# A change to a kernel

A Trainium2 kernel in raw Bass. Each change is traced through the code before it is run; then its result is given, and at the end why.

## The inputs

The reference program's inputs, by name, type and shape:

~~~text
x: float32 [50000, 256]
src: int32 [50000]
dst: int32 [50000]
edge_type_2: int32 [50000]
L0_gnn_W_rel: float32 [2, 256, 256]
L0_gnn_b_rel: float32 [2, 256]
L0_gnn_W_ih: float32 [1024, 256]
L0_gnn_b_ih: float32 [1024]
L0_gnn_b_hh: float32 [1024]
L0_gnn_W1: float32 [128, 256]
L0_gnn_b1: float32 [128]
L0_gnn_W2: float32 [128, 128]
L0_gnn_b2: float32 [128]
L0_gnn_W3: float32 [256, 128]
L0_gnn_b3: float32 [256]
~~~

## The kernel

This version passes the check below. Parts that the changes do not touch are left out, as marked.

~~~python
import concourse.bass as bass
from concourse import mybir
from contextlib import ExitStack
F32 = mybir.dt.float32
F16 = mybir.dt.float16
I32 = mybir.dt.int32
ALU = mybir.AluOpType
ACT = mybir.ActivationFunctionType
P = 128
D = 256
KH = D // P
NODES = 50000
# ... lines 13 to 15 left out
BLOCKS = 4
ROWS = 125
COLS = EDGES // BLOCKS // ROWS
PAIR = 2 * P
BLOCK_PAIRS = (ROWS * COLS + 2 * (PAIR - 1)) // PAIR
BLOCK_TILES = 2 * BLOCK_PAIRS
BLOCK_SLOTS = BLOCK_PAIRS * PAIR
PAIRS = BLOCKS * BLOCK_PAIRS
TILES = 2 * PAIRS
# ... lines 25 to 27 left out
PARTS = 3
SRC_LOW, DST_LOW = 5, 10
DST_HIGH = NODES.bit_length() - DST_LOW
# ... lines 31 to 36 stand in the diff
AGG_PART = AGG_ROWS // P * D
# ... lines 38 to 44 stand in the diff
CHUNKS = 6
WEIGHT_LOADS = 14
CHUNK_ROWS = [0, 512, 768, 128, 640, 896]
# ... lines 48 to 59 stand in the diff
    def slot(self, ring):
        assert self.unroll % ring == 0
        return self.u % ring
    def turn(self, ring):
        return self.j * (self.unroll // ring) + self.u // ring
# ... lines 65 to 70 stand in the diff
    def within(self, count):
        return not isinstance(self.j, int) or 0 <= self.n < count
# ... lines 73 to 86 stand in the diff
        ctx.enter_context(nc.allow_non_contiguous_dma(reason="bias columns, once"))
        def sb(name, shape, dt=F32):
            return ctx.enter_context(nc.sbuf_tensor(name, shape, dt))
        def sem(name):
            return ctx.enter_context(nc.semaphore(name))
        bank = [ctx.enter_context(nc.psum_tensor(f"bank{i}", [P, 512], F32)) for i in range(8)]
        agg = nc.dram_tensor("agg", (AGG_ROWS, D), F32).ap()
        dst_rows = nc.dram_tensor("dst_rows", (TILES, P), F32).ap()
        iotaf = sb("iotaf", [P, P])
        part_id = sb("part_id", [P, 1])
        ident = sb("ident", [P, P])
        ones = sb("ones", [P, P])
        ones16 = sb("ones16", [P, PAIR], F16)
        earlier = sb("earlier", [P, SAME_BLOCKS, P], F16)
# ... lines 101 to 103 left out
        src_slot = sb("src_slot", [P, TILES], I32)
        dst_slot = sb("dst_slot", [P, TILES])
        pair_rel = sb("pair_rel", [1, PAIRS], I32)
        REL_W = KH * 2 * D
        relT = sb("relT", [P, NUM_REL * REL_W], F16)
        relT_v = relT[:, :].rearrange("p (r k s o) -> p r k s o", r=NUM_REL, k=KH, s=2)
        ihT = sb("ihT", [P, KH, 2, CHUNKS * P], F16)
        w1T = sb("w1T", [P, 2, KH * RH], F16)
        w2T = sb("w2T", [P, 2, RH], F16)
        w3T = sb("w3T", [P, 2, D], F16)
        brel_parts = sb("brel_parts", [P, NUM_REL * D], F16)
# ... lines 115 to 129 left out
        s_hi = sb("s_hi", [P, 2, KH * PAIR], F16)
        s_lo = sb("s_lo", [P, 2, KH * PAIR], F16)
        h_hi = sb("h_hi", [P, 2, KH * PAIR], F16)
        h_lo = sb("h_lo", [P, 2, KH * PAIR], F16)
        m_hi = sb("m_hi", [P, 4, 2 * D], F16)
        m_lo = sb("m_lo", [P, 4, 2 * D], F16)
        same = sb("same", [P, 2, SAME_BLOCKS, P], F16)
        same_before = sb("same_before", [P, 2, SAME_BLOCKS, P], F16)
        count_tmp = sb("count_tmp", [P, 2, SAME_BLOCKS, P], F16)
        before = sb("before", [P, 4, 2])
# ... lines 140 to 143 left out
        def tmp(name, shape, dt=F32):
            return prep_ctx.enter_context(nc.sbuf_tensor(name, shape, dt))
        upper = tmp("upper", [P, P])
        zeros = tmp("zeros", [P, ZERO_W])
        edge_i = tmp("edge_i", [ROWS, 3, BLOCKS, COLS], I32)
        rel_f = tmp("rel_f", [ROWS, BLOCKS, COLS])
        is_rel = tmp("is_rel", [ROWS, 2, BLOCKS, COLS])
        cum = tmp("cum", [ROWS, 2, BLOCKS, COLS])
        row_total = tmp("row_total", [ROWS, 2 * BLOCKS])
        prefix = tmp("prefix", [P, 4 * BLOCKS])
        slot_a = tmp("slot_a", [ROWS, BLOCKS, COLS])
        slot_b = tmp("slot_b", [ROWS, BLOCKS, COLS])
        slot_i = tmp("slot_i", [ROWS, BLOCKS, COLS], I32)
        tile_i = tmp("tile_i", [ROWS, BLOCKS, COLS], I32)
        tile16 = tmp("tile16", [ROWS, BLOCKS * COLS], F16)
        lane16 = tmp("lane16", [ROWS, BLOCKS * COLS], F16)
        parts_i = tmp("parts_i", [ROWS, PARTS, BLOCKS * COLS], I32)
        mixed_i = tmp("mixed_i", [ROWS, 2, BLOCKS * COLS], I32)
        dst_1 = tmp("dst_1", [ROWS, BLOCKS * COLS], I32)
# ... lines 163 to 171 stand in the diff
        dst_plus = tmp("dst_plus", [P, BLOCKS * BLOCK_TILES])
        dst_mark = tmp("dst_mark", [P, BLOCKS * BLOCK_TILES])
        dst_row_sb = tmp("dst_row_sb", [BLOCK_TILES, BLOCKS, P])
        rel_nat = tmp("rel_nat", [P, NUM_REL, KH, D])
        ih_nat = tmp("ih_nat", [P, CHUNKS, D])
        w1_nat = tmp("w1_nat", [P, D])
        w2_nat = tmp("w2_nat", [P, RH])
        w3_nat = tmp("w3_nat", [P, KH, RH])
        brel_row = tmp("brel_row", [2, NUM_REL * D])
        brel_hi = tmp("brel_hi", [2, NUM_REL * D], F16)
        prep_ctx.close()
        agg_in = sb("agg_in", [P, 2, UT, D])
        a_hi = sb("a_hi", [P, 2, KH, UNIT], F16)
        a_lo = sb("a_lo", [P, 2, KH, UNIT], F16)
# ... lines 186 to 191 left out
        hn_hi = sb("hn_hi", [P, 2, KH, UNIT], F16)
        hn_lo = sb("hn_lo", [P, 2, KH, UNIT], F16)
        x1 = sb("x1", [P, UNIT])
        x1_hi = sb("x1_hi", [P, UNIT], F16)
        x1_lo = sb("x1_lo", [P, UNIT], F16)
        x2 = sb("x2", [P, UNIT])
        x2_hi = sb("x2_hi", [P, UNIT], F16)
        x2_lo = sb("x2_lo", [P, UNIT], F16)
        y = sb("y", [P, 2, UT, D])
        edges_in = sem("edges_in")
# ... lines 202 to 208 stand in the diff
        prefix_read = sem("prefix_read")
        hot_is_ready = sem("hot_is_ready")
        iota_ready = sem("iota_ready")
        hot_ready = sem("hot_ready")
        hot_last_ready = sem("hot_last_ready")
        hot_used = sem("hot_used")
        block_placed = sem("block_placed")
        block_out = sem("block_out")
        pair_rel_ready = sem("pair_rel_ready")
        src_slots_ready = sem("src_slots_ready")
        dst_slots_ready = sem("dst_slots_ready")
# ... lines 220 to 225 stand in the diff
        w_lo = sem("w_lo")
        bias_ready = sem("bias_ready")
        src_loaded = [sem(f"src_loaded{i}") for i in range(8)]
# ... lines 229 to 240 left out
        s_hi_ready = sem("s_hi_ready")
        s_ready = sem("s_ready")
# ... lines 243 to 278 left out
        def weight_groups():
# ... lines 280 to 284 left out
            for k in range(KH):
                for part in range(2):
                    cs = range(part * CHUNKS // 2, (part + 1) * CHUNKS // 2)
                    cols = slice(part * half, (part + 1) * half)
# ... lines 289 to 294 left out
            return groups
        GROUPS = weight_groups()
        W_BANK = [bank[4 + g % 4] for g in range(len(GROUPS))]
# ... lines 298 to 309 stand in the diff
            return t[bass.ds(unit_rows(u), UNIT), :].rearrange("(p t) d -> p t d", t=UT)
        block = ctx.enter_context(nc.Block())
        @block.sync
        def _(sp):
            for i, t in enumerate((src, dst, rel)):
                sp.dma_start(edge_i[:, i, :, :], t.rearrange("(b p c) -> p b c", b=BLOCKS, c=COLS)).then_inc(edges_in, 16)
            for r in range(NUM_REL):
                sp.dma_start(rel_nat[:, r, :, :], w_rel[r, :, :].rearrange("(c p) i -> p c i", p=P)).then_inc(weights_in, 16)
            for c in range(CHUNKS // KH):
                row = CHUNK_ROWS[c]
                sp.dma_start(ih_nat[:, c::CHUNKS // KH, :],
                             w_ih[row:row + D, :].rearrange("(h p) i -> p h i", p=P)).then_inc(weights_in, 16)
            sp.dma_start(w1_nat[:, :], w1).then_inc(weights_in, 16)
            sp.dma_start(w2_nat[:, :], w2).then_inc(weights_in, 16)
            sp.dma_start(w3_nat[:, :, :], w3.rearrange("(c p) i -> p c i", p=P)).then_inc(weights_in, 16)
            sp.wait_ge(zero_tile, 1)
            sp.wait_ge(edges_in, 48)
# ... lines 327 to 347 stand in the diff
                    wait_from(sp, same_ready, (g.n - 1) * 2)
# ... lines 349 to 354 stand in the diff
                k = at + 2
                if k.within(UNITS):
                    wait_from(sp, a_turned, k.n - 1)
                    sp.dma_start(agg_in[:, k.slot(2), :, :], unit_view(agg, k.n)).then_inc(agg_loaded[k.slot(2)], 16)
                k = at - 3
                if k.within(UNITS):
                    sp.wait_ge(x_added[k.slot(2)], 16 * (k.turn(2) + 1))
                    if isinstance(k.n, int) and k.n == UNITS - 1:
                        sp.wait_ge(stored[(k - 1).slot(2)], 16 * ((k - 1).turn(2) + 1))
                    sp.dma_start(unit_view(out, k.n), y[:, k.slot(2), :, :]).then_inc(stored[k.slot(2)], 16)
            run_steps(sp, -2, last=UNITS + 3, step=node_step, **NODE_RUN)
            for s in range(2):
                sp.wait_ge(stored[s], 16 * len(range(s, UNITS, 2)))
        @block.gpsimd
        def _(pool):
# ... lines 370 to 380 left out
            def step(at):
                if not at.odd:
                    return
                k = at - 4
                if k.within(PAIRS):
# ... lines 386 to 392 stand in the diff
                    for t in range(QUAD):
                        e = k - 1 + t // 2
                        nc.gpsimd.indirect_dma_start(
                            out=agg[:, :],
                            out_offset=bass.IndirectOffsetOnAxis(ap=scatter_idx[:, e.slot(8), t % 2:t % 2 + 1], axis=0),
                            in_=summed[:, g.slot(4), t, :], in_offset=None, compute_op=ALU.add).then_inc(scattered, 16)
                for k in (at + 7, at + 8):
                    if k.within(PAIRS):
                        pool.wait_ge(src_loaded[k.slot(8)], 16 * (k.turn(8) + 1))
                        wait_from(pool, normed, k.n - 7)
                        pool.sem_inc(gathers_cleared, 1)
                        for t in range(2):
                            nc.gpsimd.indirect_dma_start(
                                out=xg[:, k.slot(8), t, :], out_offset=None, in_=x[:, :],
                                in_offset=bass.IndirectOffsetOnAxis(ap=src_ring[:, k.slot(8), t:t + 1], axis=0)
                            ).then_inc(gathered[k.slot(8)], 16)
            run_steps(pool, -8, last=PAIRS + 5, step=step, **EDGE_RUN)
            def node_step(at):
                k = at - 2
                if k.within(UNITS):
                    pool.wait_ge(y_ready, k.n + 1)
                    nc.gpsimd.dma_start(out=y[:, k.slot(2), :, :], in_=unit_view(x, k.n),
                                        accum_op=ALU.add).then_inc(x_added[k.slot(2)], 16)
            run_steps(pool, 2, last=UNITS + 2, step=node_step, **NODE_RUN)
        @block.scalar
        def _(act):
# ... lines 419 to 425 left out
            nc.scalar.copy(iota16[:, :, :], iotaf[0:ROWS, :].unsqueeze(2).to_broadcast([ROWS, P, BATCH])).then_inc(iota_ready, 1)
            for g, (_, targets) in enumerate(GROUPS):
                act.wait_ge(w_turned, g + 1)
                for lo, hi, to_hi, _, k in targets:
                    last = nc.scalar.copy(to_hi, part_view(W_BANK[g], lo, hi, k))
# ... lines 431 to 450 stand in the diff
                    g = k.quad
                    act.wait_ge(sum_done, g.n + 1)
                    wait_from(act, scattered, (g.n - 3) * 16 * QUAD)
                    for half in range(2):
                        nc.scalar.copy(summed[:, g.slot(4), half * 2:half * 2 + 2, :].rearrange("p t d -> p (t d)"),
                                       B_G[half][:, :]).then_inc(summed_ready, 1)
# ... lines 457 to 463 stand in the diff
                    for t in range(2):
                        blocks = same_span(2 * k.odd + t)
                        last = nc.scalar.activation(count_tmp[:, k.quad.slot(2), blocks, :],
                                                    same_before[:, k.quad.slot(2), blocks, :], ACT.Copy,
                                                    accum_out=before[:, k.slot(4), t:t + 1])
                    last.then_inc(before_ready, 1)
                k = at + 2
                if k.within(PAIRS):
                    act.wait_ge(var_ready, k.n + 1)
                    nc.scalar.activation(std[:, k.slot(2), :], mean_var[:, k.slot(4), :, 1], ACT.Sqrt,
                                         bias=eps[:, 0:1]).then_inc(std_ready, 1)
                k = at - 1
                if k.within(PAIRS):
                    act.wait_ge(h_done, k.n + 1)
                    nc.scalar.activation(h_hi[:, k.slot(2), :], B_H[k.slot(2)][:, :], ACT.Relu).then_inc(h_hi_ready, 1)
                k = at + 1
                if k.within(PAIRS):
                    act.wait_ge(shift_ready, k.n + 1)
                    for t in range(2):
# ... lines 483 to 488 stand in the diff
                    nc.scalar.activation(m_hi[:, k.slot(4), :], B_M[k.slot(2)][:, :], ACT.Relu).then_inc(m_hi_ready, 1)
            run_steps(act, -2, last=PAIRS + 5, step=step, **EDGE_RUN)
            def gate(k, c):
# ... lines 492 to 500 left out
            def node_step(at):
                if at.within(UNITS):
# ... lines 503 to 506 left out
                if k.within(UNITS):
                    act.wait_ge(x1_done, k.n + 1)
                    nc.scalar.activation(x1[:, :], N_X[:, :], ACT.Relu, bias=b1_col[:, 0:1]).then_inc(x1_f_ready, 1)
                if at.within(UNITS):
                    gate(at, 3)
                k = at + 1
                if k.within(UNITS):
# ... lines 514 to 516 left out
                if at.within(UNITS):
                    gate(at, 4)
                k = at - 1
                if k.within(UNITS):
                    act.wait_ge(x2_done, k.n + 1)
                    nc.scalar.activation(x2[:, :], N_X[:, :], ACT.Relu, bias=b2_col[:, 0:1]).then_inc(x2_f_ready, 1)
                if at.within(UNITS):
# ... lines 524 to 527 left out
        def _(dve):
            done = [0]
            def chained(ins):
                done[0] += 1
                ins.then_inc(prep, 1)
                dve.wait_ge(prep, done[0])
            nc.vector.memset(zeros[:, :], 0.0).then_inc(zero_tile, 1)
# ... lines 535 to 559 left out
            chained(nc.vector.tensor_scalar(mixed_i[:, 1, :], dst_1[:, :], DST_LOW, None, ALU.arith_shift_right))
            chained(nc.vector.tensor_tensor(parts_i[:, 1, :], mixed_i[:, 0, :], mixed_i[:, 1, :], ALU.add))
            dve.wait_ge(prefix_ready, 1)
            nc.vector.tensor_copy(prefix[:, :], bank[0][:, 0:4 * BLOCKS]).then_inc(prefix_read, 1)
            dve.wait_ge(prefix_read, 1)
            nc.vector.tensor_tensor(pair_rel[:, :].rearrange("p (b q) -> p b q", b=BLOCKS), pair_start[:, :, :],
                                    prefix[0:1, 2 * BLOCKS:3 * BLOCKS].unsqueeze(2).to_broadcast([1, BLOCKS, BLOCK_PAIRS]),
                                    ALU.is_ge).then_inc(pair_rel_ready, 1)
            for b in range(BLOCKS):
                nc.vector.tensor_scalar(slot_a[:, b, :], cum[:, 0, b, :], prefix[0:ROWS, b:b + 1],
                                        -1.0 - BLOCK_SLOTS, ALU.add, ALU.add)
                last = nc.vector.tensor_scalar(slot_b[:, b, :], cum[:, 1, b, :], prefix[0:ROWS, BLOCKS + b:BLOCKS + b + 1],
                                               -1.0, ALU.add, ALU.mult)
            chained(last)
            nc.vector.tensor_tensor(slot_a[:, :, :], slot_a[:, :, :], is_rel[:, 0, :, :], ALU.mult)
            chained(nc.vector.tensor_tensor(slot_b[:, :, :], slot_b[:, :, :], is_rel[:, 1, :, :], ALU.mult))
            chained(nc.vector.scalar_tensor_tensor(out=slot_i[:, :, :].rearrange("p b c -> p (b c)"),
                                                   in0=slot_a[:, :, :].rearrange("p b c -> p (b c)"),
                                                   scalar=float(BLOCK_SLOTS),
                                                   in1=slot_b[:, :, :].rearrange("p b c -> p (b c)"),
                                                   op0=ALU.add, op1=ALU.add))
            chained(nc.vector.tensor_scalar(tile_i[:, :, :], slot_i[:, :, :], 7, None, ALU.arith_shift_right))
            chained(nc.vector.tensor_copy(tile16[:, :], tile_i[:, :, :].rearrange("p b c -> p (b c)")))
            chained(nc.vector.tensor_scalar(tile_i[:, :, :], slot_i[:, :, :], P - 1, None, ALU.bitwise_and))
            nc.vector.tensor_copy(parts16[:, :, :], parts_i[:, 0:PARTS - 1, :])
            nc.vector.tensor_copy(last_part[:, :], parts_i[:, PARTS - 1, :])
            chained(nc.vector.tensor_copy(lane16[:, :], tile_i[:, :, :].rearrange("p b c -> p (b c)")))
            for g, (_, targets) in enumerate(GROUPS):
                dve.wait_ge(w_hi, g + 1)
                for lo, hi, to_hi, to_lo, k in targets:
                    last = nc.vector.tensor_tensor(to_lo, part_view(W_BANK[g], lo, hi, k), to_hi, ALU.subtract)
                last.then_inc(w_lo, 1)
            dve.wait_ge(weights_in, 16 * WEIGHT_LOADS)
            nc.vector.tensor_tensor(gate_b[:, :], bih_col[:, :], bhh_col[:, :], ALU.add)
            chained(nc.vector.tensor_copy(brel_hi[:, :], brel_row[:, :]))
            chained(nc.vector.tensor_tensor(brel_parts[0:2, :], brel_row[:, :], brel_hi[:, :], ALU.subtract))
# ... lines 596 to 644 stand in the diff
                    dve.wait_ge(stats_ready, k.n + 1)
                k = at - 3
                if k.within(PAIRS):
                    dve.wait_ge(m_hi_ready, k.n + 1)
                    nc.vector.scalar_tensor_tensor(out=m_lo[:, k.slot(4), :], in0=B_M[k.slot(2)][:, :], scalar=0.0,
# ... lines 650 to 652 left out
                if k.within(PAIRS):
                    for t in range(2):
                        last = nc.vector.bn_aggr(mean_var[:, k.slot(4), t, :], stats[:, k.slot(2), t, :])
                    last.then_inc(var_ready, 1)
# ... lines 657 to 665 stand in the diff
                    dve.wait_ge(dst_loaded[g.slot(2)], 16 * (g.turn(2) + 1))
                    if not at.within(PAIRS):
                        wait_from(dve, sum_done, g.n - 1)
                    for t in range(2):
                        blocks = same_span(2 * k.odd + t)
                        last = nc.vector.tensor_scalar(same[:, g.slot(2), blocks, :].rearrange("p a b -> p (a b)"),
                                                       dst_ring[:, g.slot(2), 0:(2 * k.odd + t + 1) * P],
                                                       dst_slot[:, bass.ds(k.n * 2 + t, 1)], None, ALU.is_equal)
                    last.then_inc(same_ready, 1)
                k = at - 1
                if k.within(PAIRS):
                    dve.wait_ge(h_hi_ready, k.n + 1)
                    nc.vector.scalar_tensor_tensor(out=h_lo[:, k.slot(2), :], in0=B_H[k.slot(2)][:, :], scalar=0.0,
# ... lines 679 to 681 left out
                if k.within(PAIRS):
# ... lines 683 to 685 left out
                if k.within(PAIRS):
                    dve.wait_ge(before_ready, k.n + 1)
                    nc.vector.scalar_tensor_tensor(out=idx_f[:, k.slot(4), :], in0=before[:, k.slot(4), :], scalar=SPARE,
                                                   in1=dst_slot[:, bass.ds(k.n * 2, 2)], op0=ALU.mult,
                                                   op1=ALU.add).then_inc(idx_f_ready, 1)
                k = at + 2
                if k.within(PAIRS):
                    dve.wait_ge(rstd_ready, k.n + 1)
                    nc.vector.scalar_tensor_tensor(out=shift[:, k.slot(2), :], in0=mean_var[:, k.slot(4), :, 0], scalar=-1.0,
                                                   in1=rstd[:, k.slot(2), :], op0=ALU.mult,
                                                   op1=ALU.mult).then_inc(shift_ready, 1)
                k = at + 3
                if k.within(PAIRS):
# ... lines 699 to 703 left out
                if k.within(PAIRS):
                    dve.wait_ge(same_ready, k.n + 1)
                    blocks = slice(same_span(2 * k.odd).start, same_span(2 * k.odd + 1).stop)
                    nc.vector.tensor_tensor(same_before[:, k.quad.slot(2), blocks, :].rearrange("p a b -> p (a b)"),
# ... lines 708 to 713 stand in the diff
                    if not k.odd:
                        wait_from(dve, scattered, (k.quad.n - 3) * 16 * QUAD)
                    nc.vector.tensor_tensor(scatter_idx[:, k.slot(8), :], idx_f[:, k.slot(4), :], spare_row[:, 2 * k.odd:2 * k.odd + 2],
                                            ALU.min).then_inc(idx_ready, 1)
            run_steps(dve, -3, last=PAIRS + 4, step=step, **EDGE_RUN)
            def cell_of(k, half):
                dve.wait_ge(gate_ready, k.n * CHUNKS + half * 3 + 2)
                nc.vector.tensor_tensor(cell[:, half, :], g_i[:, half, :], g_g[:, half, :], ALU.mult).then_inc(cell_ready, 1)
            def hidden(k, half):
                dve.wait_ge(tcell_ready, k.n * KH + half + 1)
                nc.vector.tensor_tensor(hn[:, half, :], g_o[:, half, :], tcell[:, half, :], ALU.mult).then_inc(hn_f_ready, 1)
# ... lines 725 to 731 left out
            def result(k, part):
                rows = slice(part * UT // 2, (part + 1) * UT // 2)
# ... lines 734 to 736 left out
                ins = nc.vector.tensor_tensor(y[:, k.slot(2), rows, :],
                                              N_Y[part][:, :].rearrange("p (t d) -> p t d", t=UT // 2),
                                              b3_all[:, :].unsqueeze(1).to_broadcast([P, UT // 2, D]), ALU.add)
                if part == 1:
                    ins.then_inc(y_ready, 1)
            def node_step(at):
                if at.within(UNITS):
                    cell_of(at, 0)
                if (at - 2).within(UNITS):
                    result(at - 2, 0)
                if at.within(UNITS):
# ... lines 748 to 758 left out
                if k.within(UNITS):
# ... lines 760 to 762 left out
                if k.within(UNITS):
                    for h in range(KH):
                        dve.wait_ge(a_hi_ready, k.n * KH + h + 1)
                        last = nc.vector.scalar_tensor_tensor(out=a_lo[:, k.slot(2), h, :], in0=N_T[h][:, :],
                                                              scalar=AGG_SCALE, in1=a_hi[:, k.slot(2), h, :],
                                                              op0=ALU.mult, op1=ALU.subtract)
                    last.then_inc(a_ready, 1)
                if at.within(UNITS):
                    cell_of(at, 1)
                k = at - 1
                if k.within(UNITS):
# ... lines 774 to 777 left out
                if at.within(UNITS):
# ... lines 779 to 781 left out
            run_steps(dve, -1, last=UNITS + 2, step=node_step, **NODE_RUN)
        @block.tensor
        def _(pe):
            pe.wait_ge(ident_ready, 1)
            pe.wait_ge(totals_ready, 1)
            nc.tensor.matmul(bank[0][:, 0:2 * BLOCKS], upper[0:ROWS, :], row_total[:, :], start=True, stop=True)
            nc.tensor.matmul(bank[0][:, 2 * BLOCKS:4 * BLOCKS], ones[0:ROWS, :], row_total[:, :],
                             start=True, stop=True).then_inc(prefix_ready, 1)
            pe.wait_ge(weights_in, 16 * WEIGHT_LOADS)
            for g, (blocks, _) in enumerate(GROUPS):
                wait_from(pe, w_lo, g - 3)
# ... lines 793 to 830 stand in the diff
            def step(at):
                older, newer = (at - 2).within(PAIRS), (at - 1).within(PAIRS)
                rel_of = {}
                if older or newer:
                    first = at - 2 if older else at - 1
                    _, values = nc.values_load_multi_w_load_instructions(
                        pair_rel[0:1, bass.ds(first.n, older + newer)], engines=[mybir.EngineType.PE], min_val=0, max_val=1)
                    rel_of = dict(zip(([2] if older else []) + ([1] if newer else []), values))
# ... lines 839 to 848 stand in the diff
                if k.within(PAIRS):
                    r = rel_of[1]
                    pe.wait_ge(s_ready, k.n + 1)
                    for m in range(KH):
                        ps = B_H[k.slot(2)][:, m * PAIR:(m + 1) * PAIR]
                        nc.tensor.matmul(ps, brel_parts[:, bass.ds(r * D + m * P, P)], ones16[:, :], start=True, stop=False)
                        todo = []
                        for kk in range(KH):
                            w = [relT[:, bass.ds(r * REL_W + (kk * 2 + s) * D + m * P, P)] for s in range(2)]
                            v = [t[:, k.slot(2), kk * PAIR:(kk + 1) * PAIR] for t in (s_hi, s_lo)]
# ... lines 859 to 863 left out
                if k.within(PAIRS):
                    r = rel_of[2]
                    pe.wait_ge(h_ready, k.n + 1)
                    for t in range(2):
                        ps = B_M[k.slot(2)][:, t * D:(t + 1) * D]
                        nc.tensor.matmul(ps, ones16[:, 0:P], brel_parts[:, bass.ds(r * D, D)], start=True, stop=False)
                        todo = []
                        for kk in range(KH):
                            c = kk * PAIR + t * P
                            w = [relT[:, bass.ds(r * REL_W + (kk * 2 + s) * D, D)] for s in range(2)]
# ... lines 874 to 879 left out
                if k.within(PAIRS) and k.odd:
# ... lines 881 to 884 left out
                    for to in range(QUAD):
                        ps = B_G[to // 2][:, (to % 2) * D:(to % 2 + 1) * D]
# ... lines 887 to 889 left out
                            todo += [(same[:, g.slot(2), same_span(t).start + to, :], m[:, e.slot(4), (t % 2) * D:(t % 2 + 1) * D])
                                     for m in (m_hi, m_lo)]
# ... lines 892 to 897 stand in the diff
                wait_from(pe, gate_ready, k.n * CHUNKS + c - 2)
                if c == 0:
# ... lines 900 to 908 left out
            def turn_agg(k):
                pe.wait_ge(agg_loaded[k.slot(2)], 16 * (k.turn(2) + 1))
                wait_from(pe, a_ready, k.n)
                for h in range(KH):
                    for t in range(UT):
                        last = nc.tensor.transpose(N_T[h][:, t * P:(t + 1) * P],
                                                   agg_in[:, k.slot(2), t, h * P:(h + 1) * P], ident[:, :])
# ... lines 916 to 983 left out
~~~

## The check

Each version is built for the chip and then run in the instruction-level simulator with its race detector on. The run must end, and the outputs must be finite and agree with the reference within bounds. A version can fail by a data race, a semaphore race, a deadlock, NaN or inf, wrong values, a read of memory that it has not written, or a refusal by the build. The simulator fills memory that was never written with NaN and refuses most reads of bytes that still belong to an earlier tile.

## Change 1, to the kernel above

~~~diff
--- before.py
+++ after.py
@@ -31,6 +31,10 @@
 assert max(NODES.bit_length() - SRC_LOW, SRC_LOW + DST_HIGH, DST_LOW) <= 11
 BATCH = 4
 BATCHES = COLS // BATCH
+HOT_SLOTS = 4
+PLACE_FROM = [None, 8, 56, 104]
+DECODE_AT = [None, 32, 80, 128]
+assert all(DECODE_AT[b] - PLACE_FROM[b] == BATCHES - 1 for b in range(1, BLOCKS))
 SPARE = 65536.0
 FAR = 1.0e6
 AGG_ROWS = (-(-(NODES + QUAD * P) // P) + 1) * P
@@ -38,7 +42,8 @@
 ZERO_REPS = 48
 ZERO_W = AGG_PART // ZERO_REPS
 assert ZERO_W * ZERO_REPS == AGG_PART
-ZERO_DMAS = 6
+ZERO_DMAS = 24
+ZERO_EARLY = 11
 UNIT = 512
 UT = UNIT // P
 UNITS = -(-NODES // UNIT)
@@ -48,12 +53,12 @@
 RH = D // 2
 AGG_SCALE = 2.0 ** -6
 class At:
-    def __init__(self, j, u, unroll):
-        self.j, self.u, self.unroll = j, u, unroll
+    def __init__(self, j, u, unroll, near=0):
+        self.j, self.u, self.unroll, self.near = j, u, unroll, near
     def __add__(self, off):
-        return At(self.j, self.u + off, self.unroll)
+        return At(self.j, self.u + off, self.unroll, self.near)
     def __sub__(self, off):
-        return At(self.j, self.u - off, self.unroll)
+        return At(self.j, self.u - off, self.unroll, self.near)
     @property
     def n(self):
         return self.j * self.unroll + self.u
@@ -65,6 +70,14 @@
     @property
     def odd(self):
         return self.u % 2
+    def is_(self, n):
+        return isinstance(self.j, int) and self.n == n
+    def batch(self):
+        for b in range(1, BLOCKS):
+            first = self.near + self.u
+            if PLACE_FROM[b] <= first < PLACE_FROM[b] + BATCHES:
+                return b, self.n - PLACE_FROM[b] + b * BATCHES, (first - PLACE_FROM[b] + b * BATCHES) % HOT_SLOTS
+        return None
     @property
     def quad(self):
         return At(self.j, self.u // 2, self.unroll // 2)
@@ -73,14 +86,19 @@
 def wait_from(eng, sem, value):
     if not isinstance(value, int) or value > 0:
         eng.wait_ge(sem, value)
-def run_steps(eng, first, loop_from, loop_to, last, unroll, step):
-    for n in range(first, loop_from):
+def run_steps(eng, first, loops, last, unroll, step):
+    n = first
+    for lo, hi in loops:
+        while n < lo:
+            step(At(0, n, unroll))
+            n += 1
+        with eng.Fori(lo // unroll, hi // unroll) as j:
+            for u in range(unroll):
+                step(At(j, u, unroll, lo))
+        n = hi
+    while n < last:
         step(At(0, n, unroll))
-    with eng.Fori(loop_from // unroll, loop_to // unroll) as j:
-        for u in range(unroll):
-            step(At(j, u, unroll))
-    for n in range(loop_to, last):
-        step(At(0, n, unroll))
+        n += 1
 def build(nc, x, src, dst, rel, w_rel, b_rel, w_ih, b_ih, b_hh, w1, b1, w2, b2, w3, b3, out):
     ctx = ExitStack()
     with ctx:
@@ -163,9 +181,9 @@
         parts16 = tmp("parts16", [ROWS, PARTS - 1, BLOCKS * COLS], F16)
         last_part = tmp("last_part", [ROWS, BLOCKS * COLS])
         iota16 = tmp("iota16", [ROWS, P, BATCH], F16)
-        hot_lane = tmp("hot_lane", [ROWS, 2, P, BATCH], F16)
-        hot_is = tmp("hot_is", [ROWS, 2, BLOCK_TILES, BATCH], F16)
-        hot_tile = tmp("hot_tile", [ROWS, 2, PARTS, BLOCK_TILES, BATCH], F16)
+        hot_lane = tmp("hot_lane", [ROWS, HOT_SLOTS, P, BATCH], F16)
+        hot_is = tmp("hot_is", [ROWS, HOT_SLOTS, BLOCK_TILES, BATCH], F16)
+        hot_tile = tmp("hot_tile", [ROWS, HOT_SLOTS, PARTS, BLOCK_TILES, BATCH], F16)
         placed = tmp("placed", [P, PARTS, BLOCKS * BLOCK_TILES], I32)
         src_rest = tmp("src_rest", [P, BLOCKS * BLOCK_TILES], I32)
         dst_high = tmp("dst_high", [P, BLOCKS * BLOCK_TILES], I32)
@@ -202,7 +220,7 @@
         weights_in = sem("weights_in")
         consts = sem("consts")
         zero_tile = sem("zero_tile")
-        agg_zeroed = sem("agg_zeroed")
+        agg_zeroed = [sem(f"agg_zeroed{i}") for i in range(2)]
         prep = sem("prep")
         totals_ready = sem("totals_ready")
         prefix_ready = sem("prefix_ready")
@@ -220,6 +238,7 @@
         dst_turned = sem("dst_turned")
         dst_row_ready = sem("dst_row_ready")
         dst_rows_stored = sem("dst_rows_stored")
+        bank_cleared = sem("bank_cleared")
         ident_ready = sem("ident_ready")
         w_turned = sem("w_turned")
         w_hi = sem("w_hi")
@@ -298,12 +317,14 @@
         def part_view(b, lo, hi, k):
             v = b[:, lo:hi]
             return v.rearrange("p (k o) -> p k o", k=k) if k > 1 else v
-        B_T, B_H, B_M, B_G = (bank[0:2], bank[2:4], bank[4:6], bank[6:8])
+        B_T, B_P, B_H, B_M, B_G = (bank[0], bank[1], bank[2:4], bank[4:6], bank[6:8])
         N_T, N_C, N_X, N_Y = (bank[0:2], bank[2:5], bank[5], bank[6:8])
-        EDGE_RUN = dict(loop_from=16, loop_to=PAIRS - 16, unroll=8)
-        NODE_RUN = dict(loop_from=4, loop_to=UNITS - 4, unroll=2)
+        EDGE_RUN = dict(loops=((16, 32), (40, 56), (56, 80), (88, 104), (104, 128), (136, PAIRS - 16)), unroll=8)
+        NODE_RUN = dict(loops=((4, UNITS - 4),), unroll=2)
         def same_span(t):
             return slice(t * (t + 1) // 2, (t + 1) * (t + 2) // 2)
+        ROWS_COL = PARTS * BLOCK_TILES
+        assert ROWS_COL + P <= 512
         def unit_rows(u):
             return min(u * UNIT, NODES - UNIT) if isinstance(u, int) else u * UNIT
         def unit_view(t, u):
@@ -327,21 +348,34 @@
             sp.wait_ge(weights_in, 16 * WEIGHT_LOADS)
             agg_z = agg.rearrange("(p r) d -> p (r d)", p=P).rearrange("p (n w) -> p n w", w=ZERO_W)
             per = ZERO_REPS // ZERO_DMAS
-            for i in range(ZERO_DMAS):
+            def zero_piece(i):
+                if i >= 2:
+                    sp.wait_ge(agg_zeroed[i % 2], 16 * (i // 2))
                 sp.dma_start(agg_z[:, i * per:(i + 1) * per, :],
-                              zeros[:, :].unsqueeze(1).to_broadcast([P, per, ZERO_W])).then_inc(agg_zeroed, 16)
+                             zeros[:, :].unsqueeze(1).to_broadcast([P, per, ZERO_W])).then_inc(agg_zeroed[i % 2], 16)
+            def store_rows(b):
+                sp.wait_ge(dst_row_ready, b + 1)
+                sp.dma_start(dst_rows[b * BLOCK_TILES:(b + 1) * BLOCK_TILES, :],
+                             dst_row_sb[:, b, :]).then_inc(dst_rows_stored, 16)
+            for i in range(ZERO_EARLY):
+                zero_piece(i)
             sp.wait_ge(src_slots_ready, 1)
             def step(at):
+                for b in range(1, BLOCKS):
+                    if at.is_(DECODE_AT[b] + 4):
+                        sp.wait_ge(src_slots_ready, b + 1)
+                    if at.is_(DECODE_AT[b] + 6):
+                        store_rows(b)
+                    if at.is_(DECODE_AT[b] + 7):
+                        sp.wait_ge(dst_rows_stored, 16 * (b + 1))
                 k = at + 10
                 if k.within(PAIRS):
                     wait_from(sp, gathered[k.slot(8)], k.turn(8) * 32)
                     sp.dma_start(src_ring[:, k.slot(8), :],
                                  src_slot[:, bass.ds(k.n * 2, 2)]).then_inc(src_loaded[k.slot(8)], 16)
                 k = at
-                if isinstance(k.n, int) and k.n == 0:
-                    sp.wait_ge(dst_row_ready, 1)
-                    sp.dma_start(dst_rows.rearrange("(b t) p -> t b p", b=BLOCKS),
-                                 dst_row_sb[:, :, :]).then_inc(dst_rows_stored, 16)
+                if at.is_(0):
+                    store_rows(0)
                     sp.wait_ge(dst_rows_stored, 16)
                 if k.within(PAIRS) and not k.odd:
                     g = k.quad
@@ -349,6 +383,9 @@
                     sp.dma_start(dst_ring[:, g.slot(2), :],
                                  dst_rows[bass.ds(g.n * QUAD, QUAD), :].rearrange("t p -> (t p)").partition_broadcast(P)
                                  ).then_inc(dst_loaded[g.slot(2)], 16)
+                for i in range(ZERO_EARLY, ZERO_DMAS):
+                    if at.is_(i - ZERO_EARLY):
+                        zero_piece(i)
             run_steps(sp, -10, last=PAIRS, step=step, **EDGE_RUN)
             sp.wait_ge(scattered, 32 * PAIRS)
             def node_step(at):
@@ -386,7 +423,8 @@
                     g = k.quad
                     pool.wait_ge(idx_ready, k.n + 1)
                     if isinstance(k.n, int) and g.n == 0:
-                        pool.wait_ge(agg_zeroed, 16 * ZERO_DMAS)
+                        for i in range(2):
+                            pool.wait_ge(agg_zeroed[i], 8 * ZERO_DMAS)
                     pool.wait_ge(summed_ready, (g.n + 1) * 2)
                     wait_from(pool, scattered, g.n * 16 * QUAD)
                     pool.sem_inc(scatters_cleared, 1)
@@ -431,20 +469,18 @@
                 last.then_inc(w_hi, 1)
             def times_last_part(n, q):
                 act.wait_ge(hot_is_ready, n + 1)
-                wait_from(act, hot_used, n - 1)
+                wait_from(act, hot_used, n - HOT_SLOTS + 1)
                 for c in range(BATCH):
                     last = nc.scalar.activation(hot_tile[:, q, PARTS - 1, :, c], hot_is[:, q, :, c], ACT.Copy,
                                                 scale=last_part[:, bass.ds(n * BATCH + c, 1)])
                 last.then_inc(hot_last_ready, 1)
-            for n in range(2):
-                times_last_part(n, n % 2)
-            with act.Fori(1, BLOCKS * BATCHES // 2) as g:
-                for q in range(2):
-                    times_last_part(g * 2 + q, q)
-            for b in range(BLOCKS):
+            def copy_block(b):
                 act.wait_ge(block_placed, b + 1)
                 nc.scalar.copy(placed[:, :, b * BLOCK_TILES:(b + 1) * BLOCK_TILES],
-                               bank[b][:, 0:PARTS * BLOCK_TILES].rearrange("p (n t) -> p n t", n=PARTS)).then_inc(block_out, 1)
+                               B_P[:, 0:PARTS * BLOCK_TILES].rearrange("p (n t) -> p n t", n=PARTS)).then_inc(block_out, 1)
+            for n in range(BATCHES):
+                times_last_part(n, n % HOT_SLOTS)
+            copy_block(0)
             def step(at):
                 k = at - 4
                 if k.within(PAIRS) and k.odd:
@@ -457,7 +493,7 @@
                 k = at
                 if k.within(PAIRS):
                     act.wait_ge(s_turned, k.n + 1)
-                    nc.scalar.activation(s_hi[:, k.slot(2), :], B_T[k.slot(2)][:, :], ACT.Relu).then_inc(s_hi_ready, 1)
+                    nc.scalar.activation(s_hi[:, k.slot(2), :], B_T[:, :], ACT.Relu).then_inc(s_hi_ready, 1)
                 k = at - 3
                 if k.within(PAIRS):
                     act.wait_ge(same_before_ready, k.n + 1)
@@ -483,6 +519,12 @@
                         last = nc.scalar.activation(xn[:, k.slot(2), t, :], xg[:, k.slot(8), t, :], ACT.Identity,
                                                     bias=shift[:, k.slot(2), t:t + 1], scale=rstd[:, k.slot(2), t:t + 1])
                     last.then_inc(normed, 1)
+                for b in range(1, BLOCKS):
+                    if at.is_(DECODE_AT[b] + 2):
+                        copy_block(b)
+                if at.batch():
+                    _, n, q = at.batch()
+                    times_last_part(n, q)
                 k = at - 2
                 if k.within(PAIRS):
                     act.wait_ge(m_done, k.n + 1)
@@ -596,49 +638,41 @@
             nc.vector.tensor_copy(brel_parts[0:1, :], brel_hi[0:1, :]).then_inc(bias_ready, 1)
             def over(ap, width):
                 return ap.unsqueeze(1).to_broadcast([ROWS, width, BATCH])
-            def is_tile(n, q):
-                wait_from(dve, hot_ready, n - 1)
-                wait_from(dve, hot_last_ready, n - 1)
+            def hot_batch(n, q):
+                wait_from(dve, hot_last_ready, n - HOT_SLOTS + 1)
                 nc.vector.tensor_tensor(hot_is[:, q, :, :], iota16[:, 0:BLOCK_TILES, :],
                                         over(tile16[:, bass.ds(n * BATCH, BATCH)], BLOCK_TILES),
                                         ALU.is_equal).then_inc(hot_is_ready, 1)
-            def times_parts(n, q):
+                wait_from(dve, hot_used, n - HOT_SLOTS + 1)
+                nc.vector.tensor_tensor(hot_lane[:, q, :, :], iota16[:, :, :],
+                                        over(lane16[:, bass.ds(n * BATCH, BATCH)], P), ALU.is_equal)
                 dve.wait_ge(hot_is_ready, n + 1)
-                wait_from(dve, hot_used, n - 1)
                 nc.vector.tensor_tensor(hot_tile[:, q, 0:PARTS - 1, :, :],
                                         hot_is[:, q, :, :].unsqueeze(1).to_broadcast([ROWS, PARTS - 1, BLOCK_TILES, BATCH]),
                                         parts16[:, :, bass.ds(n * BATCH, BATCH)].unsqueeze(2).to_broadcast(
-                                            [ROWS, PARTS - 1, BLOCK_TILES, BATCH]), ALU.mult)
-                nc.vector.tensor_tensor(hot_lane[:, q, :, :], iota16[:, :, :],
-                                        over(lane16[:, bass.ds(n * BATCH, BATCH)], P),
-                                        ALU.is_equal).then_inc(hot_ready, 1)
+                                            [ROWS, PARTS - 1, BLOCK_TILES, BATCH]), ALU.mult).then_inc(hot_ready, 1)
+            def decode_block(b):
+                t = slice(b * BLOCK_TILES, (b + 1) * BLOCK_TILES)
+                dve.wait_ge(block_out, b + 1)
+                nc.vector.tensor_scalar(src_rest[:, t], placed[:, 1, t], DST_HIGH, None, ALU.arith_shift_right)
+                chained(nc.vector.tensor_scalar(dst_high[:, t], placed[:, 1, t], (1 << DST_HIGH) - 1, None, ALU.bitwise_and))
+                nc.vector.scalar_tensor_tensor(out=src_slot[:, t], in0=placed[:, 0, t], scalar=float(1 << SRC_LOW),
+                                               in1=src_rest[:, t], op0=ALU.mult, op1=ALU.add).then_inc(src_slots_ready, 1)
+                chained(nc.vector.scalar_tensor_tensor(out=dst_plus[:, t], in0=dst_high[:, t], scalar=float(1 << DST_LOW),
+                                                       in1=placed[:, 2, t], op0=ALU.mult, op1=ALU.add))
+                chained(nc.vector.tensor_scalar(dst_mark[:, t], dst_plus[:, t], 0.0, FAR, ALU.is_equal, ALU.mult))
+                nc.vector.scalar_tensor_tensor(out=dst_slot[:, t], in0=dst_plus[:, t], scalar=-1.0,
+                                               in1=dst_mark[:, t], op0=ALU.add, op1=ALU.add).then_inc(dst_slots_ready, 1)
+            def copy_rows(b):
+                dve.wait_ge(dst_turned, b + 1)
+                nc.vector.tensor_copy(dst_row_sb[:, b, :],
+                                      B_P[0:BLOCK_TILES, ROWS_COL:ROWS_COL + P]).then_inc(dst_row_ready, 1)
+                dve.wait_ge(dst_slots_ready, b + 1)
             dve.wait_ge(iota_ready, 1)
-            is_tile(0, 0)
-            for n in range(2):
-                is_tile(n + 1, (n + 1) % 2)
-                times_parts(n, n % 2)
-            with dve.Fori(1, BLOCKS * BATCHES // 2 - 1) as g:
-                for q in range(2):
-                    is_tile(g * 2 + q + 1, (q + 1) % 2)
-                    times_parts(g * 2 + q, q)
-            is_tile(BLOCKS * BATCHES - 1, 1)
-            for n in range(BLOCKS * BATCHES - 2, BLOCKS * BATCHES):
-                times_parts(n, n % 2)
-            dve.wait_ge(block_out, BLOCKS)
-            nc.vector.tensor_scalar(src_rest[:, :], placed[:, 1, :], DST_HIGH, None, ALU.arith_shift_right)
-            chained(nc.vector.tensor_scalar(dst_high[:, :], placed[:, 1, :], (1 << DST_HIGH) - 1, None, ALU.bitwise_and))
-            nc.vector.scalar_tensor_tensor(out=src_slot[:, :], in0=placed[:, 0, :], scalar=float(1 << SRC_LOW),
-                                           in1=src_rest[:, :], op0=ALU.mult, op1=ALU.add).then_inc(src_slots_ready, 1)
-            chained(nc.vector.scalar_tensor_tensor(out=dst_plus[:, :], in0=dst_high[:, :], scalar=float(1 << DST_LOW),
-                                                   in1=placed[:, 2, :], op0=ALU.mult, op1=ALU.add))
-            chained(nc.vector.tensor_scalar(dst_mark[:, :], dst_plus[:, :], 0.0, FAR, ALU.is_equal, ALU.mult))
-            nc.vector.scalar_tensor_tensor(out=dst_slot[:, :], in0=dst_plus[:, :], scalar=-1.0,
-                                           in1=dst_mark[:, :], op0=ALU.add, op1=ALU.add).then_inc(dst_slots_ready, 1)
-            dve.wait_ge(dst_turned, 1)
-            for b in range(BLOCKS):
-                last = nc.vector.tensor_copy(dst_row_sb[:, b, :], bank[4][0:BLOCK_TILES, b * P:(b + 1) * P])
-            last.then_inc(dst_row_ready, 1)
-            dve.wait_ge(dst_slots_ready, 1)
+            for n in range(BATCHES):
+                hot_batch(n, n % HOT_SLOTS)
+            decode_block(0)
+            copy_rows(0)
             def step(at):
                 k = at + 2
                 if k.within(PAIRS):
@@ -657,9 +691,12 @@
                 k = at
                 if k.within(PAIRS):
                     dve.wait_ge(s_hi_ready, k.n + 1)
-                    nc.vector.scalar_tensor_tensor(out=s_lo[:, k.slot(2), :], in0=B_T[k.slot(2)][:, :], scalar=0.0,
+                    nc.vector.scalar_tensor_tensor(out=s_lo[:, k.slot(2), :], in0=B_T[:, :], scalar=0.0,
                                                    in1=s_hi[:, k.slot(2), :], op0=ALU.max,
                                                    op1=ALU.subtract).then_inc(s_ready, 1)
+                if at.batch():
+                    _, n, q = at.batch()
+                    hot_batch(n, q)
                 k = at - 2
                 if k.within(PAIRS):
                     g = k.quad
@@ -708,6 +745,11 @@
                                             same[:, k.quad.slot(2), blocks, :].rearrange("p a b -> p (a b)"),
                                             earlier[:, blocks, :].rearrange("p a b -> p (a b)"),
                                             ALU.mult).then_inc(same_before_ready, 1)
+                for b in range(1, BLOCKS):
+                    if at.is_(DECODE_AT[b] + 3):
+                        decode_block(b)
+                    if at.is_(DECODE_AT[b] + 5):
+                        copy_rows(b)
                 k = at - 3
                 if k.within(PAIRS):
                     dve.wait_ge(idx_f_ready, k.n + 1)
@@ -793,38 +835,30 @@
                 for i, w in enumerate(blocks):
                     last = nc.tensor.transpose(W_BANK[g][:, i * P:(i + 1) * P], w, ident[:, :])
                 last.then_inc(w_turned, 1)
-            def place(n, b, q):
+            def place(n, q):
                 pe.wait_ge(hot_ready, n + 1)
                 pe.wait_ge(hot_last_ready, n + 1)
                 for c in range(BATCH):
-                    last = nc.tensor.matmul(bank[b][:, 0:PARTS * BLOCK_TILES], hot_lane[:, q, :, c],
+                    last = nc.tensor.matmul(B_P[:, 0:PARTS * BLOCK_TILES], hot_lane[:, q, :, c],
                                             hot_tile[:, q, :, :, c].rearrange("p n t -> p (n t)"), start=False, stop=False)
                 last.then_inc(hot_used, 1)
-            def clear(b, start):
-                return nc.tensor.matmul(bank[b][:, 0:PARTS * BLOCK_TILES], zeros[:, 0:P],
+            def clear(start):
+                return nc.tensor.matmul(B_P[:, 0:PARTS * BLOCK_TILES], zeros[:, 0:P],
                                         zeros[:, 0:PARTS * BLOCK_TILES], start=start, stop=not start)
+            def turn_rows(b):
+                pe.wait_ge(dst_slots_ready, b + 1)
+                nc.tensor.transpose(B_P[0:BLOCK_TILES, ROWS_COL:ROWS_COL + P],
+                                    dst_slot[:, b * BLOCK_TILES:(b + 1) * BLOCK_TILES], ident[:, :]).then_inc(dst_turned, 1)
             pe.wait_ge(zero_tile, 1)
             pe.wait_ge(prefix_read, 1)
-            for b in range(BLOCKS):
-                clear(b, True)
-                first, end = b * BATCHES, (b + 1) * BATCHES
-                if first % 2:
-                    place(first, b, 1)
-                with pe.Fori((first + 1) // 2, end // 2) as g:
-                    for q in range(2):
-                        place(g * 2 + q, b, q)
-                if end % 2:
-                    place(end - 1, b, 0)
-                clear(b, False).then_inc(block_placed, 1)
+            clear(True)
+            for n in range(BATCHES):
+                place(n, n % HOT_SLOTS)
+            clear(False).then_inc(block_placed, 1)
             pe.wait_ge(w_lo, len(GROUPS))
-            pe.wait_ge(dst_slots_ready, 1)
-            for b in range(BLOCKS):
-                last = nc.tensor.transpose(bank[4][0:BLOCK_TILES, b * P:(b + 1) * P],
-                                           dst_slot[:, b * BLOCK_TILES:(b + 1) * BLOCK_TILES], ident[:, :])
-            last.then_inc(dst_turned, 1)
+            turn_rows(0)
             pe.wait_ge(bias_ready, 1)
             pe.wait_ge(pair_rel_ready, 1)
-            pe.wait_ge(dst_row_ready, 1)
             def products(parts):
                 (a_h, a_l), (b_h, b_l) = parts
                 return (a_h, b_h), (a_l, b_h), (a_h, b_l)
@@ -839,10 +873,11 @@
                 k = at
                 if k.within(PAIRS):
                     pe.wait_ge(normed, k.n + 1)
+                    wait_from(pe, s_ready, k.n)
                     for h in range(KH):
                         for t in range(2):
                             c = h * PAIR + t * P
-                            last = nc.tensor.transpose(B_T[k.slot(2)][:, c:c + P],
+                            last = nc.tensor.transpose(B_T[:, c:c + P],
                                                        xn[:, k.slot(2), t, h * P:(h + 1) * P], ident[:, :])
                     last.then_inc(s_turned, 1)
                 k = at - 1
@@ -892,6 +927,18 @@
                         for i, (lhs, rhs) in enumerate(todo):
                             last = nc.tensor.matmul(ps, lhs, rhs, start=i == 0, stop=i == len(todo) - 1)
                     last.then_inc(sum_done, 1)
+                for b in range(1, BLOCKS):
+                    if at.is_(PLACE_FROM[b] - 1 if b == 1 else DECODE_AT[b - 1] + 6):
+                        pe.wait_ge(dst_row_ready, b)
+                        pe.wait_ge(block_out, b)
+                        clear(True)
+                    if at.is_(DECODE_AT[b] + 2):
+                        clear(False).then_inc(block_placed, 1)
+                    if at.is_(DECODE_AT[b] + 4):
+                        turn_rows(b)
+                if at.batch():
+                    _, n, q = at.batch()
+                    place(n, q)
             run_steps(pe, 0, last=PAIRS + 4, step=step, **EDGE_RUN)
             pe.wait_ge(summed_ready, PAIRS)
             def chunk(k, c):
~~~

### Trace

**Step 1. The hunks, in order.**
- Constants: `HOT_SLOTS = 4`, `PLACE_FROM`, `DECODE_AT`, `ZERO_DMAS` 6 to 24, `ZERO_EARLY = 11`.
- `At` gains `near`, `is_`, `batch`. `run_steps` takes a list of loops.
- `hot_lane`, `hot_is`, `hot_tile` go from 2 slots to 4.
- `agg_zeroed` becomes two semaphores. `bank_cleared` is declared; no printed line uses it.
- `B_T` is bank 0 alone and `B_P` is bank 1. `EDGE_RUN` has six loops. `ROWS_COL` is new.
- SP: zero pieces are throttled and spread; `dst_rows` is stored per block.
- Pool: waits for `8 * ZERO_DMAS` on both zero semaphores.
- ACT, DVE, PE: blocks 1 to 3 are placed and decoded inside the edge run; PE waits on `s_ready` before reusing `B_T`.

**Step 2. Sizes and loop boundaries.** The new assert gives BATCHES = 25, so COLS = 100, BLOCK_PAIRS = 13010 // 256 = 50, BLOCK_TILES = 100, PAIRS = 200. `ROWS_COL + P` = 428 fits 512. All loop limits (16, 32, 40, 56, 80, 88, 104, 128, 136, 184) are multiples of 8. Does `batch()` agree inside loops? In (16, 32), `near + u` is 16..23, always in block 1, and `n` is `self.n - 8 + 25`; each trip adds 8, so q = n % 4 holds. Steps 8..15 and 32 are unrolled: batches 25..32 and 49. The same works from 56 to 80 and from 104 to 128. The `is_` steps (0..12, 34..39, 82..87, 130..135) all lie in unrolled stretches, so none is skipped.

**Step 3. Hot slots.** DVE batch n waits `hot_last_ready >= n-3`, so ACT has finished reading `hot_is` of n-4. DVE's own multiply of n-4 also reads that slot, and the `hot_ready` wait is gone. Does anything order it? Batch n-1 executed `dve.wait_ge(hot_is_ready, n)`, met by a DVE instruction issued after that multiply, and the Trainium skill's ScalarE/VectorE/GpSimdE queue description is strict FIFO. `hot_lane` and `hot_tile` are written after `hot_used >= n-3`, meaning PE has finished n-4. PE waits for both ready counts at n+1.

**Step 4. Bank 1.** `clear(True)` writes columns 0:300, 25 batches accumulate, and `clear(False)` signals. ACT copies after `block_placed`. `turn_rows(b)` writes columns 300:428 only after `dst_slots_ready >= b+1`, which follows DVE's `block_out` wait, so ACT's read is over. The next `clear(True)` waits for `dst_row_ready` and `block_out` at b. It uses start=True on 128 output partitions, so stale written-bits from the transpose are cleared and the bits of columns 0:300 are set again (the Trainium skill's PSUM page). No bank overlap appears.

**Step 5. Bank 0.** Transposes of pair k wait `s_ready >= k`. `s_lo(k-1)` itself waits for `s_hi_ready`, so both readers are finished. For k = 0 the earlier `prefix_read` wait covers the bank. A cycle? `s_lo(k-1)` needs, through `s_hi_ready`, `s_turned` k, from PE step k-1. None on this chain.

**Step 6. Decode timing.** Block 1 starts at pair 50. SP reads `src_slot` for it at step 40 and waits `src_slots_ready >= 2` at step 36; DVE decodes at 35. Rows are turned by PE at 36, copied by DVE at 37, stored by SP at 38 and waited for at 39; the read of `dst_rows` row 100 is at 50. Chain: PE 34, ACT 34, DVE 35, PE 36, DVE 37, SP 38, always forward in steps. Blocks 2 and 3 repeat it at 82..87 and 130..135, before steps 90/100 and 140/150.

**Step 7. Zero pieces, counts.** `per` = 48 // 24 = 2, so the 24 pieces cover 48 repeats. Piece i waits `16 * (i // 2)` on its parity: with i = 2, the value 16 means piece 0 has landed. At most one is in flight per semaphore, so a value cannot be met by a mixture. The pool wants 8 * 24 = 192 = 16 * 12 on each, hence all 24 pieces.

**Step 8. Zero pieces, when issued.** Pieces 0..10 go before the run. Piece i from 11 goes at the end of SP step i - 11, so piece 23 at SP step 12. When does the pool want them? The scatter has `k = at - 4` on odd steps only; the first in range is at = 5, k = 1, `g.n == 0`. So pool step 5 stops until SP has finished step 12. Can SP reach step 12 while pool stands at step 5?

**Step 9. SP by hand against the pool.** At each SP step, before the piece, stands `wait_from(sp, gathered[k.slot(8)], k.turn(8) * 32)` with k = at + 10. A pair adds 2 * 16 = 32 to its slot. Pool steps gather at+7 and at+8: step 1 gathers 8, 9; step 3 gathers 10, 11; step 5 gathers 12, 13, but in program order after the scatter block and its zero waits.
- SP step 6: k = 16, slot 0, value 64: pairs 0 and 8, issued by pool step 1. Passes.
- SP step 8: k = 18, slot 2, pairs 2 and 10. Passes.
- SP step 9: k = 19, slot 3, pairs 3 and 11. Passes, and piece 20 is issued.
- SP step 10: k = 20, slot 4, turn 20 // 8 = 2, value 64: pairs 4 and 12. Pair 12 is not issued, so `gathered[4]` stays at 32.

Piece 21 stands after that wait in the same step. Issued so far are pieces 0..20: 11 even ones give 176, 10 odd ones give 160. Both are below 192.

**Step 10. Is there any way out?** Only `zero_piece` increments `agg_zeroed`, and only SP calls it. Only the pool's gather loop increments `gathered[4]` in the printed code, and the gather of pair 12 sits behind the pool's wait. The pool's queue cannot pass its own wait. The cycle is closed: pool step 5 needs pieces 21..23, SP step 10 needs the gather of pair 12, and that is in pool step 5. It depends on no timing. Before the change all six pieces were issued ahead of the run, so no such edge existed.

**Step 11. Remaining places.** `zeros`, `placed` and the hot buffers are temporaries whose space is reused in the node phase; SP loads `agg_in` only after `scattered` reaches 32 * PAIRS, behind all the steps above. The new slots add 2048 + 1600 + 4800 bytes per partition to the temporaries; the total cannot be formed from the printed lines.

**Step 12. Weighing.** The slots, banks and decode hand-offs hold on the printed lines. The spread of the zeroing does not: SP stops at step 10 with 21 of 24 pieces issued and the pool stops at step 5, on every schedule. A space refusal is only a possibility. The forecast is a hang early in the edge run.

Verdict before the run: it deadlocks (chance of passing: 3 in 100).

### Result

The version deadlocked.

~~~text
DeadlockException: Deadlock detected!
simulate(): machine quiescent with 17 timeline(s) still parked — deadlock:
  core 0 I-13420: parked on SemWait { wait: SyncWait { sync_type: semaphore, id: 164, ant_name: Some("m_ready"), wait_mode: sem_ge_imm, wait_value: Some(8), wait_reg: None }, receive_overhead_ns: 12 }
  core 0 I-1371: parked on SemWait { wait: SyncWait { sync_type: semaphore, id: 104, ant_name: Some("agg_zeroed0"), wait_mode: sem_ge_imm, wait_value: Some(192), wait_reg: None }, receive_overhead_ns: 8 }
  core 0 I-151: parked on SemWait { wait: SyncWait { sync_type: semaphore, id: 143, ant_name: Some("gathered4"), wait_mode: sem_ge_imm, wait_value: Some(64), wait_reg: None }, receive_overhead_ns: 0 }
  core 0 I-3795: parked on SemWait { wait: SyncWait { sync_type: semaphore, id: 166, ant_name: Some("same_before_ready"), wait_mode: sem_ge_imm, wait_value: Some(8), wait_reg: None }, receive_overhead_ns: 8 }
  core 0 I-7324: parked on SemWait { wait: SyncWait { sync_type: semaphore, id: 143, ant_name: Some("gathered4"), wait_mode: sem_ge_imm, wait_value: Some(64), wait_reg: None }, receive_overhead_ns: 7 }
[cut]
~~~

## Trying a fix

Step 10 found the cycle: `agg_zeroed0` parked at 192 is the pool's zero wait, `gathered4` at 64 is the wait for pair 12. `ZERO_EARLY = 11` leaves pieces 21 to 23 behind it. All must be issued by SP step 9: 23 - 9 = 14 early pieces.

~~~diff
--- before.py
+++ after.py
@@ -44,5 +44,5 @@
 assert ZERO_W * ZERO_REPS == AGG_PART
 ZERO_DMAS = 24
-ZERO_EARLY = 11
+ZERO_EARLY = 14
 UNIT = 512
 UT = UNIT // P
~~~

Pieces 14 to 23 now go out at SP steps 0 to 9, and step 9 needs only pairs 3 and 11, gathered by pool step 3. Both semaphores can reach 192 before SP meets pair 12. Each piece still waits only for its parity's previous one, and no buffer grows. What remains is a second fault hidden by the early stop, in the placing of blocks 1 to 3 or in space reuse through left-out lines; the printed hand-offs look sound. Chance of passing: 80 in 100.

The patched version passed the check.

The run confirms that 14 early pieces remove the deadlock and that the hand-offs after it pass the check; the patched version was not run on a chip. The patch cures the fault. Pieces 11 to 13 move ahead of `sp.wait_ge(src_slots_ready, 1)`, which gives up a little of the spread, while ten pieces stay in SP steps 0 to 9.

## Why change 1 failed

The rule comes from the code: increments needed by a waiting queue must not stand behind a wait which that queue has yet to satisfy. In the first kernel every zero piece was issued before SP's run, so the pool's wait for all of them never depended on a gather. A chip would hang too (not run), since each wait sits in its engine's instruction stream ahead of what the other needs.

The trace in hindsight. The forecast of the trace was right. Step 9 decided it, with step 8 placing the pool's wait at step 5 and step 10 closing the cycle.

The patched version keeps the slots, bank 1 sharing and per-block decode of steps 3 to 6, so those hold for the checker. The space doubt of step 11 is settled: the failing version was built and ran, and the patched version passed. Step 9 did not test SP's `same_ready` wait at step 8; the pass shows that this wait is no obstacle before piece 23 at step 9.

To carry over. When work that one queue issued up front is spread over its pipelined steps, find the last piece's step and the consumer's first wait for all pieces, then check every wait the producer meets before that piece against what the consumer issues only after its own wait, directly or through a third queue that waits for it.
